# A change to a kernel

A Trainium2 kernel in raw Bass. Each change is traced through the code before it is run; then its result is given, and at the end why.

## The inputs

From the reference program:

~~~python
kernel_name = 'mk_xattn_ffn_d1_seqx_r4_c658c3'
~~~

The reference program's inputs, by name, type and shape:

~~~text
x: float32 [2, 512, 512]
ctx_2048: float32 [2, 1024, 512]
mask_BxSxS2_ff0: float32 [2, 512, 1024]
L0_xattn_wq: float32 [512, 512]
L0_xattn_bq: float32 [512]
L0_xattn_wk: float32 [512, 512]
L0_xattn_bk: float32 [512]
L0_xattn_wv: float32 [512, 512]
L0_xattn_bv: float32 [512]
L0_xattn_wo: float32 [512, 512]
L0_xattn_bo: float32 [512]
L0_ffn_wq_gate: int32 [1408, 512]
L0_ffn_s_gate: float32 [1408]
L0_ffn_wq_up: int32 [1408, 512]
L0_ffn_s_up: float32 [1408]
L0_ffn_wq_down: int32 [512, 1408]
L0_ffn_s_down: float32 [512]
~~~

## The kernel

This version passes the check below. Parts that the changes do not touch are left out, as marked.

~~~python
from contextlib import ExitStack
import concourse.bass as bass
from concourse import mybir
P = 128
ALU = mybir.AluOpType
ACT = mybir.ActivationFunctionType
F32 = mybir.dt.float32
F32R = mybir.dt.float32r
BF16 = mybir.dt.bfloat16
I32 = mybir.dt.int32
AX_X = mybir.AxisListType.X
AX_XY = mybir.AxisListType.XY
LN_EPS = 1e-5
# ... lines 14 to 18 left out
def xattn_ffn(nc, x, ctx_t, mask, wq, wk_t, wv_t, wo, bq, bk, bv, bo,
              w_gate, w_up, w_down, s_gate, s_up, s_down, out):
    B, N, C = x.shape
    NB, _, CC, LB = ctx_t.shape
    L = mask.shape[2]
    H = 16
    D = C // H
    NT = N // P
    OT = C // P
    LC = L // P
    HG = P // D
    G = B * OT
    HT = w_gate.shape[0]
    BLK = L // LB
    INV_SQRT_D = float(D) ** -0.5
# ... lines 34 to 40 stand in the diff
    q_hi_d = nc.dram_tensor("q_hi_d", [B, C, N], F32, kind="Internal").ap()
    q_lo_d = nc.dram_tensor("q_lo_d", [B, C, N], F32, kind="Internal").ap()
    v_d = nc.dram_tensor("v_d", [B, L, C], F32, kind="Internal").ap()
    with ExitStack() as ctx:
        def sb(name, shape, dt, scope=None):
            return (scope or ctx).enter_context(nc.sbuf_tensor(name, shape, dt))
        def sem(name):
            return ctx.enter_context(nc.semaphore(name))
        ps = ctx.enter_context(nc.psum_tensor("ps", [P, 8, 512], F32))
        ident = sb("ident", [P, P], F32)
        ident_b = sb("ident_b", [P, P], BF16)
        ones = sb("ones", [P, D], F32)
        x_sb = sb("x_sb", [P, B * NT, C], F32)
        o_sb = sb("o_sb", [P, B * NT, C], F32)
        wo_t = sb("wo_t", [P, CC, C], BF16)
        swo_bc = sb("swo_bc", [P, C], F32)
        sgate = sb("sgate", [P, HT], F32)
        sup = sb("sup", [P, HT], F32)
        bk_c = sb("bk_c", [P, OT], F32)
        bq_c = sb("bq_c", [P, OT], F32)
        bqs = sb("bqs", [P, OT], F32)
        swq = sb("swq", [P, OT], F32)
# ... lines 63 to 68 stand in the diff
        qmx = sb("qmx", [P, 6, NT], F32)
        qsc = sb("qsc", [P, 6, NT], F32)
        qin = sb("qin", [P, 6, NT], F32)
        eps_c = sb("eps_c", [P, 1], F32)
        mask_sum = sb("mask_sum", [P, B * NT], F32)
        mflag = sb("mflag", [P, 1], F32)
        mflag_r = sb("mflag_r", [1, 1], F32)
        mflag_i = sb("mflag_i", [1, 1], I32)
        neg_m = sb("neg_m", [P, 2, NT, HG], F32)
# ... lines 78 to 83 stand in the diff
        v_gr[0] = sb("v_gr0", [P, LC, P], F32)
        y_a = o_sb[:, 0:NT, :]
        w_row = o_sb[:, NT:2 * NT, :]
        with ExitStack() as a:
            c_hi, c_lo = [None] * 2, [None] * 2
            c_hi[0] = sb("c_hi0", [P, CC, LB], F32R, a)
            c_lo[0] = sb("c_lo0", [P, CC, LB], F32R, a)
            raw = sb("raw", [P, RAW, LB], F32, a)
            c_hi[1] = sb("c_hi1", [P, CC, LB], F32R, a)
# ... lines 93 to 101 stand in the diff
            bv_bc = sb("bv_bc", [P, C], F32, a)
            bo_bc = sb("bo_bc", [P, C], F32, a)
            mask_abs = sb("mask_abs", [P, L], BF16, a)
            qb_a = sb("qb_a", [P, 2, NT, C], BF16, a)
        with ExitStack() as a:
            for i in range(1, SLOTS):
                k_st[i] = sb(f"k_st{i}", [P, HG, L], F32R, a)
# ... lines 109 to 114 left out
            mask_sb[1] = sb("mask_sb1", [P, NT, L], F32, a)
        qb_c = mask_sb[0][:, 0, :].bitcast(BF16).rearrange("p (t c) -> p t c", c=C)
        qo_t = mask_sb[0][:, 1, :].bitcast(BF16).rearrange("p (c n) -> p c n", n=N)
        xn2 = mask_sb[0][:, 2:4, :].rearrange("p t (u c) -> p (t u) c", c=C)
        with ExitStack() as a:
# ... lines 120 to 129 left out
        w_gu = [[k_st[0][:, k, 512 * i:512 * i + 512] for k in range(2)] for i in range(2)]
        w_dn = [k_st[0][:, 2, 512 * i:512 * i + 512] for i in range(2)] + [late[:, 0, i, :] for i in range(2)]
        h_hi = [k_st[0][:, 3, N * i:N * i + N] for i in range(2)] + [late[:, 1, i, :] for i in range(2)]
# ... lines 133 to 137 left out
        d_x = [sem(f"d_x{b}") for b in range(B)]
        d_bias = sem("d_bias")
        d_w_row = sem("d_w_row")
        d_mask = [sem(f"d_mask{b}") for b in range(B)]
        consts = sem("consts")
        dve_order = sem("dve_order")
        hi_done = sem("hi_done")
        lo_done = sem("lo_done")
# ... lines 146 to 155 stand in the diff
        q_rounded = sem("q_rounded")
        q_turned_act = sem("q_turned_act")
        q_turned_dve = sem("q_turned_dve")
        scale_row_done = sem("scale_row_done")
        qf_ready = sem("qf_ready")
        mask_seen = sem("mask_seen")
        flag_ready = sem("flag_ready")
# ... lines 163 to 165 left out
        krows = sem("krows")
# ... lines 167 to 194 left out
        h_hi_done = sem("h_hi_done")
        h_lo_done = sem("h_lo_done")
        h_lo_last = sem("h_lo_last")
        down_done = sem("down_done")
        rows_full = sem("rows_full")
        out_mul = sem("out_mul")
# ... lines 201 to 207 stand in the diff
        ONE_BANK = ("S", "F")
        WQ_SET, X_SET, WO_SET, O_SET = 0, 1, 3, 4
        fills, emptied, count, holds = {}, {}, [0] * 8, {}
        reads = dict.fromkeys("KVTSQF", 0)
        turn = 0
        for kind, n, bank0 in PROJ:
            for j in range(1 if kind in ONE_BANK else 4):
# ... lines 215 to 220 left out
                half = (reads["T"] - 1) // 4 * 2 + j % 2 + 1
                emptied[key] = {
                    "K": (k_lo_done, reads["K"] + reads["Q"]),
                    "V": (v_copied, reads["V"]),
                    "T": (q_turned_act if j < 2 else q_turned_dve, half),
                    "S": (scale_row_done, reads["S"]),
                    "Q": (k_lo_done, reads["K"] + reads["Q"]),
                    "F": (flag_ready, 2),
# ... lines 229 to 234 left out
        item_of_ctx = [1, 3, 4, 5]
        item_of_w = [0, 2]
        def chunks_of(*items):
            return [k for k, (n, _c) in enumerate(CHUNKS) if n in items]
        def split_target(k):
            (kind, n), c = ITEMS[CHUNKS[k][0]], CHUNKS[k][1]
# ... lines 241 to 247 stand in the diff
        def quad(g, lc):
            return LC * g + lc
        AHEAD = 6
        PER_STEP = UNITS // LC
        ROWS_LC = (UNITS - AHEAD) // PER_STEP
        SET = 4
# ... lines 254 to 269 left out
        def attention_over(engine):
            engine.wait_ge(pv_done, LC * G)
            for half in range(2):
                engine.wait_ge(*added[G * LC - 1, half])
        PLACES = [("tile", 0), ("output",)] + [("tile", n) for n in range(1, B * HT)]
        for kind, j, before in (("O", 0, 4), ("O", 2, 5), ("W", 0, 6), ("W", 2, 7), ("N", 0, 10), ("N", 2, 10)):
# ... lines 276 to 281 left out
        def ring_of_step(g, lc):
            ahead = [divmod(UNITS * (g + 1) + AHEAD + PER_STEP * lc + i, UNITS) for i in range(PER_STEP)]
            units = [("M", of, u) for of, u in ahead if of < G]
            rows = [("R", g + 1)] if lc == ROWS_LC and g + 1 < G else []
            turned = [("T", g - 1)] if lc == TURN_LC and g >= 1 else []
            return units, rows, turned, [("tail", *TAIL_AT[g, lc])] if (g, lc) in TAIL_AT else []
        RING = [("M", 0, u) for u in range(UNITS)]
        RING += [("R", 0)] + [("M", 1, u) for u in range(AHEAD)]
# ... lines 290 to 299 left out
        def ring_banks(key):
            if key == ("T", G - 1):
# ... lines 302 to 305 left out
        def ring_emptied(key):
            kind, g = key[:2]
            if kind == "M":
# ... lines 309 to 331 left out
                    added[q, half] = (added_dve if who else added_pool, adds[who])
                    if q % SET == 1:
                        added[q - 1, half] = added[q, half]
        def score_bank(lc, j):
            return 4 + (HG * lc + j) % 3
        def unit(u):
# ... lines 338 to 353 stand in the diff
            def load_chunks(ks):
                for k in ks:
                    n, c = CHUNKS[k]
                    kind, i = ITEMS[n]
                    if k >= RAW:
                        sp.wait_ge(lo_done, k - RAW + 1)
# ... lines 360 to 365 left out
            sp.dma_start(w_row, wq.rearrange("(t p) c -> p t c", p=P)).then_inc(d_w_row, 16)
# ... lines 367 to 369 left out
            load_x(0)
            load_chunks(chunks_of(2))
            sp.dma_start(bv_bc[:, :], bv.partition_broadcast(P)).then_inc(d_bias, 16)
            sp.dma_start(bo_bc[:, :], bo.partition_broadcast(P)).then_inc(d_bias, 16)
            sp.dma_start(sgate[:, :], s_gate).then_inc(d_bias, 16)
            sp.dma_start(sup[:, :], s_up).then_inc(d_bias, 16)
# ... lines 376 to 393 stand in the diff
                        sp.dma_start(dst[b, P * j:P * j + P, col:col + 512],
# ... lines 395 to 409 stand in the diff
                    sp.dma_start(stack[i][D * s:D * s + D, :, :].bitcast(F32),
                                 src[b, rows, :].rearrange("(h p) n -> p h n", p=D)).then_inc(d_kqg[i], 16)
            def load_k(g):
                load_stack(g, k_st, (k_hi_d, k_hi_d, k_lo_d))
            def load_q(g):
                load_stack(g, q_st, (q_hi_d, q_lo_d, q_hi_d))
            def load_v(g):
                b, rows, i = g // OT, slice(P * (g % OT), P * (g % OT) + P), g % SLOTS
                sp.dma_start(v_gr[i][:, :, :],
                             v_d[b, :, rows].rearrange("(t p) d -> p t d", p=P)).then_inc(d_vg[i], 16)
            def load_rows(g):
                sp.wait_ge(m_rows_act, g + 1)
                for j in range(HG):
# ... lines 423 to 436 stand in the diff
            stored()
            load_q(0)
            load_v(0)
            store_kq("K", 2)
            for key in (("K", 2, 3), ("V", 2, 3)):
# ... lines 442 to 446 left out
            store_kq("Q", 1)
            store_kq("K", 3)
# ... lines 449 to 452 left out
            sp.wait_ge(krows, 1)
            for i in range(1, SLOTS):
                sp.dma_start(k_st[i][3 * D:3 * D + 1, :, :].bitcast(F32),
                             k_st[0][3 * D:3 * D + 1, :, :].bitcast(F32)).then_inc(d_ones, 16)
# ... lines 457 to 460 left out
            sp.dma_start(mask_sb[1][:, :, :],
                         mask[1].rearrange("(t p) l -> p t l", p=P)).then_inc(d_mask[1], 16)
# ... lines 463 to 483 left out
            for n in range(B * HT):
# ... lines 485 to 491 left out
            sp.wait_ge(d_out, 16 * B * NT)
        @block.tensor
        def _(pe):
# ... lines 495 to 499 left out
            def split_product(kind, n, by_chunk, ahead):
                i = n % 2
                item = max(item_of_ctx[n], item_of_w[0 if kind == "K" else 1])
                def product(c, j):
                    bank = fill((kind, n, j)) if c == 0 else fills[kind, n, j][0]
                    cols = slice(P * j, P * j + P)
                    if kind == "K":
# ... lines 507 to 521 left out
                else:
                    pe.wait_ge(lo_done, CHUNKS.index((item, CC - 1)) + 1)
                    for j in range(4):
                        units = iter(units_of_tile.get((kind, n, j), ()))
# ... lines 526 to 533 left out
            def project(steps, ahead=None):
                for kind, n, _bank in steps:
                    if kind in "KV":
                        split_product(kind, n, n < 2, ahead)
                    elif kind == "T":
                        pe.wait_ge(q_rounded, n + 1)
                        for j in range(4):
                            bank = fill((kind, n, j))
                            dst = ps[:, bank, :].bitcast(BF16)
                            for c in range(CC):
                                mm = pe.transpose(dst[:, P * c:P * c + P], qb_a[:, n % 2, j, P * c:P * c + P],
                                                  ident_b[:, :])
                            mm.then_inc(full[bank], 1)
                    elif kind == "S":
# ... lines 548 to 553 left out
                    elif kind == "Q":
                        pe.wait_ge(q_turned_act, 2 * (X_SET + n + 1))
                        pe.wait_ge(q_turned_dve, 2 * (X_SET + n + 1))
                        for j in range(4):
                            bank = fill((kind, n, j))
                            for c in range(CC):
                                mm = pe.matmul(ps[:, bank, :], wq_t[:, c, P * j:P * j + P], qx_t[:, c, :],
                                               start=(c == 0), stop=(c == CC - 1))
                            mm.then_inc(full[bank], 1)
            def mask_flag(key):
                pe.wait_ge(flag_ready, 1)
                bank = fill(("F", 0, 0))
                pe.transpose(ps[0:1, bank, 0:P], mflag[:, 0:1], ident[:, :]).then_inc(full[bank], 1)
            pe.wait_ge(consts, 7)
            project(PROJ[:FIRST], mask_flag)
            pe.wait_ge(flag_ready, 2)
            masked = pe.value_load(mflag_i[0:1, 0:1], min_val=0, max_val=1)
            def sums(g):
                bank, _ = ring_banks(("U", g))
                for k in range(LC // SET):
# ... lines 574 to 576 left out
                    for j in range(HG):
                        mm = pe.matmul(ps[D * j:D * j + D, bank, :], ones[:, :],
# ... lines 579 to 581 left out
            def turn_output(g):
                pe.wait_ge(ot_copied, g + 1)
                pe.wait_ge(sum_copied, g + 1)
                for bank, src in zip(ring_banks(("T", g)), (ot_sb, sm_sb)):
# ... lines 586 to 589 left out
            def tail_content(b, kind, j, bank):
                if kind == "O":
                    pe.wait_ge(q_rounded, O_SET + b + 1)
                elif kind == "W":
# ... lines 594 to 597 left out
                for c in range(CC):
                    if kind == "O":
                        dst = ps[:, bank, :].bitcast(BF16)
                        mm = pe.transpose(dst[:, P * c:P * c + P], qb_c[:, j, P * c:P * c + P], ident_b[:, :])
                    elif kind == "W":
# ... lines 603 to 607 left out
            def attention(with_mask):
# ... lines 609 to 617 left out
                def max_unit(g, u):
                    j, nt = unit(u)
                    for lh, bank in enumerate(ring(("M", g, u))):
                        mm = pe.matmul(ps[:, bank, :], q_st[g % SLOTS][0:3 * D, j, P * nt:P * nt + P],
                                       k_st[g % SLOTS][0:3 * D, j, 512 * lh:512 * lh + 512],
                                       start=True, stop=not with_mask)
                        if with_mask:
                            if (g, u, lh) == (OT, 0, 0):
                                pe.wait_ge(d_mask[1], 32)
                            mm = pe.matmul(ps[:, bank, :], ident[:, :],
                                           mask_sb[g // OT][:, nt, 512 * lh:512 * lh + 512],
# ... lines 629 to 636 left out
                def scores(g, lc, heads):
                    for j in heads:
# ... lines 639 to 641 left out
                        elif g >= 1:
                            pe.wait_ge(exp_done, HG * LC * g)
                        bank = score_bank(lc, j)
                        rows = 3 * D if with_mask else 3 * D + 1
                        mm = pe.matmul(ps[:, bank, :], k_st[g % SLOTS][0:rows, j, P * lc:P * lc + P],
                                       q_st[g % SLOTS][0:rows, j, :], start=True, stop=not with_mask)
                        if with_mask:
                            for nt in range(NT):
                                part = ps[:, bank, P * nt:P * nt + P]
                                pe.matmul(part, mask_sb[g // OT][:, nt, P * lc:P * lc + P], ident[:, :],
# ... lines 652 to 655 left out
                def weighted_values(g, lc):
# ... lines 657 to 662 left out
                    for j in range(HG):
                        mm = pe.matmul(ps[D * j:D * j + D, OUT_BANK, :], v_gr[g % SLOTS][:, lc, D * j:D * j + D],
# ... lines 665 to 678 left out
                for g in range(G):
                    if g == 0:
                        pe.wait_ge(krows, 1)
                    elif g < SLOTS:
# ... lines 683 to 739 left out
            def operands(n):
                pe.wait_ge(wd_done, n + 1)
                if n == B * HT - 1:
# ... lines 743 to 764 left out
            for p, (kind, *what) in enumerate(PLACES):
                if kind == "tile":
                    n = what[0]
                    gate_up(n)
                    if LAG <= n < B * HT - DEEP + LAG:
# ... lines 770 to 772 left out
                elif kind == "output":
# ... lines 774 to 778 left out
            down(B * HT - DEEP)
            for nt in range(NT):
                for n in range(B * HT - DEEP + 1, B * HT):
# ... lines 782 to 786 left out
        def _(act):
            def split_hi(ks):
                for k in ks:
                    act.wait_ge(d_raw[k % RAW], 16 * (k // RAW + 1))
                    kind, n = ITEMS[CHUNKS[k][0]]
                    if kind == "c" and n >= 2:
                        products_done(act, ("K", n - 2, 3))
                        products_done(act, ("V", n - 2, 3))
                    act.activation(split_target(k)[0], raw[:, k % RAW, :], ACT.Copy).then_inc(hi_done, 1)
            def content(key):
                bank, n = fills[key]
                act.wait_ge(full[bank], n)
                return bank
            def scale_rows(s, src, dst):
                act.wait_ge(q_scale, s + 1)
                for t in range(NT):
                    ins = act.activation(dst(t), src(t), ACT.Copy, scale=qin[:, s, t:t + 1])
                ins.then_inc(q_scaled, 1)
            def copy_turned(kind, s, n, dst):
                if s == X_SET + 1:
                    content(("Q", 0, 3))
                for j in (0, 1):
                    bank = content((kind, n, j))
# ... lines 810 to 836 stand in the diff
                act.wait_ge(m_full, g + 1)
                bank, _ = ring_banks(("R", g))
                if g >= 1:
                    act.wait_ge(d_rows, 16 * HG * g)
                act.activation(m_row[:, :], ps[0:HG, bank, :], ACT.Copy).then_inc(m_rows_act, 1)
            def v_tiles(n):
                for j in range(4):
# ... lines 844 to 852 stand in the diff
                rows = y_a if s in (X_SET, X_SET + 1) else w_row
                scale_rows(s, lambda t: rows[:, t, :], lambda t: rows[:, t, :])
            split_hi(chunks_of(0, 1, 2))
            scale_set(WQ_SET)
# ... lines 857 to 874 stand in the diff
            copy_turned("T", 2, 2, qx_t)
            kq_tiles("Q", 1)
            copy_turned("T", 3, 3, wo_t)
            kq_tiles("K", 3)
            v_tiles(3)
            def exps(g, lc, j):
# ... lines 881 to 926 left out
            def tail_part(b, kind, j, bank):
                if kind == "O" and b == 1 and j < 2:
                    copy_turned_output(j, bank)
                elif kind == "N":
                    copy_norm(b, j, bank)
            projections_over(act)
            for g in range(G):
                for lc in range(LC):
                    for j in range(HG):
# ... lines 936 to 938 left out
                        elif g >= 1 and (lc, j) == (SUM_LC, HG - 1):
# ... lines 940 to 950 left out
            for p, (kind, *what) in enumerate(PLACES):
# ... lines 952 to 967 left out
                elif n >= 2:
# ... lines 969 to 974 left out
        def _(dve):
            order = [0]
            def then(ins):
                order[0] += 1
                ins.then_inc(dve_order, 1)
                dve.wait_ge(dve_order, order[0])
            def content(key):
                bank, n = fills[key]
                dve.wait_ge(full[bank], n)
                return bank
            def split_lo(ks):
                for k in ks:
                    dve.wait_ge(hi_done, k + 1)
                    hi, lo = split_target(k)
                    dve.tensor_tensor(lo, raw[:, k % RAW, :], hi.bitcast(F32), ALU.subtract).then_inc(lo_done, 1)
            def statistics(b, tiles=range(NT)):
# ... lines 991 to 1001 stand in the diff
                    then(dve.scalar_tensor_tensor(rt[:, b, :], rs[:, b, :], -0.5, rs[:, b, :], ALU.mult, ALU.mult))
                    then(dve.tensor_tensor(rt[:, b, :], rt[:, b, :], ve[:, b, :], ALU.mult))
                    then(dve.scalar_tensor_tensor(rs[:, b, :], rt[:, b, :], 1.5, rs[:, b, :], ALU.add, ALU.mult))
            def normalise(b, dst):
                for t in range(NT):
                    ins = dve.tensor_scalar(dst[:, t, :], x_sb[:, NT * b + t, :], mv[:, b, t, 0:1],
                                            rs[:, b, t:t + 1], ALU.subtract, ALU.mult)
                    if dst is xn2:
                        ins.then_inc(xn2_done, 1)
                    elif t == NT - 1:
                        then(ins)
            def steps(s, src):
                then(dve.tensor_reduce(qmx[:, s, :], src, AX_X, ALU.max, apply_absolute_value=True))
                steps_from_largest(s)
            def largest(s, src, t):
                then(dve.tensor_reduce(qmx[:, s, t:t + 1], src[:, t, :], AX_X, ALU.max, apply_absolute_value=True))
            def steps_from_largest(s):
                then(dve.tensor_scalar(qsc[:, s, :], qmx[:, s, :], 1.0 / QMAX, QUANT_EPS, ALU.mult, ALU.max))
                dve.reciprocal(qin[:, s, :], qsc[:, s, :]).then_inc(q_scale, 1)
            def round_rows(s, src, dst, before):
                dve.wait_ge(q_scaled, s + 1 if s < O_SET else s)
                then(dve.tensor_scalar(src, src, -QMAX, ROUND, ALU.max, ALU.add))
                if before and before[0] == "T":
                    content(before)
                elif before:
                    dve.wait_ge(tail_full, tail_count(0, *before))
                dve.tensor_scalar(dst, src, -ROUND, QMAX, ALU.add, ALU.min).then_inc(q_rounded, 1)
            def copy_turned(kind, s, n, dst):
                if s == X_SET + 1:
                    content(("Q", 0, 3))
                for j in (2, 3):
                    bank = content((kind, n, j))
                    dve.tensor_copy(dst[:, :, P * j:P * j + P],
                                    ps[:, bank, 0:256].bitcast(BF16).rearrange("p (c n) -> p c n", c=CC)
# ... lines 1036 to 1042 stand in the diff
                                         ALU.add, ALU.subtract).then_inc(k_lo_done, 1)
            def k_tile(n, j):
                low_part(content(("K", n, j)), bk_c[:, j:j + 1])
            def q_tiles(n):
                for j in range(4):
                    bank = content(("Q", n, j))
                    dve.scalar_tensor_tensor(ps[:, bank, :], ps[:, bank, :], swq[:, j:j + 1], sx_bc[:, :],
                                             ALU.mult, ALU.mult).then_inc(qf_ready, 1)
                for j in range(4):
                    low_part(fills["Q", n, j][0], bqs[:, j:j + 1])
            def scale_row(s, dst):
                key = ("S", s, 0)
                bank = content(key)
                dve.tensor_copy(dst[:, :], ps[:, bank, :]).then_inc(scale_row_done, 1)
                dve.wait_ge(*emptied[key])
            def maxima(units):
                for _m, g, u in units:
                    j, nt = unit(u)
                    bank, _ = ring_banks(("M", g, u))
                    dve.wait_ge(max_full, UNITS * g + u + 1)
                    dve.tensor_reduce(neg_m[:, g % 2, nt, j:j + 1], ps[:, bank:bank + 2, :], AX_XY, ALU.max,
                                      negate=True).then_inc(max_read, 1)
            split_lo(chunks_of(0, 1))
            dve.wait_ge(d_w_row, 16)
            steps(WQ_SET, w_row)
# ... lines 1068 to 1073 stand in the diff
                k_tile(0, j)
            round_rows(WQ_SET, w_row, qb_a[:, 0, :, :], None)
            inverse_std(0)
            normalise(0, y_a)
            steps(X_SET, y_a)
            dve.tensor_scalar(swq[:, :], qsc[:, WQ_SET, :], INV_SQRT_D, None, ALU.mult)
# ... lines 1080 to 1110 stand in the diff
                maxima(units_of_tile.get(("V", 2, j), ()))
            copy_turned("T", 2, 2, qx_t)
            scale_row(X_SET + 1, sx_bc)
            q_tiles(1)
            copy_turned("T", 3, 3, wo_t)
            scale_row(WO_SET, swo_bc)
            for j in range(4):
                maxima(units_of_tile["K", 3, j])
                k_tile(3, j)
            for j in range(4):
                maxima(key for key in units_of_tile.get(("V", 3, j), ()) if key[0] == "M")
            def normalise_output(g):
# ... lines 1123 to 1126 left out
                then(dve.reciprocal(rsum[:, :].rearrange("p (t h) -> p t h", h=HG),
                                    ps[:, ring_banks(("T", g))[1], :].rearrange("p (t h d) -> p t h d", t=NT, h=HG)[:, :, :, 0]))
                dve.tensor_tensor(
                    o_sb[:, NT * b:NT * b + NT, P * hg:P * hg + P].rearrange("p t (h d) -> p t h d", d=D),
                    ps[:, ring_banks(("T", g))[0], :].rearrange("p (t h d) -> p t h d", t=NT, d=D),
                    rsum[:, :].rearrange("p (t h) -> p t h", h=HG).unsqueeze(3).to_broadcast([P, NT, HG, D]),
                    ALU.mult).then_inc(o_done, 1)
            def residual(b, t, bank):
                n = NT * b + t
                dve.wait_ge(tail_full, tail_count(b, "W", t))
                then(dve.scalar_tensor_tensor(ps[:, bank, :], ps[:, bank, :], qsc[:, O_SET + b, t:t + 1],
                                              swo_bc[:, :], ALU.mult, ALU.mult))
                dve.tensor_tensor(x_sb[:, n, :], x_sb[:, n, :], ps[:, bank, :], ALU.add).then_inc(x1_done, 1)
            def copy_turned_output(b, j, bank):
# ... lines 1141 to 1143 left out
                dst = qo_t[:, :, P * j:P * j + P]
                src = ps[:, bank, 0:256].bitcast(BF16).rearrange("p (c n) -> p c n", c=CC)
                if b == 0:
                    ins = dve.tensor_scalar(dst, src, -QMAX, QMAX, ALU.max, ALU.min)
                else:
                    ins = dve.tensor_copy(dst, src)
# ... lines 1150 to 1155 left out
            def tail_part(b, kind, j, bank):
                if kind == "O" and (b == 0 or j >= 2):
                    copy_turned_output(b, j, bank)
                elif kind == "W":
                    residual(b, j, bank)
                elif kind == "N":
                    subtract_norm(b, j, bank)
            def convert(n, parts):
# ... lines 1164 to 1166 left out
                elif 2 not in parts:
                    dve.wait_ge(u_full, n - 1)
                elif n >= DEEP:
# ... lines 1170 to 1173 left out
                for k in parts:
                    ins = dve.tensor_scalar(w_dn[n % DEEP] if k == 2 else w_gu[i][k], w_int[:, i, k, :],
                                            -ZERO_POINT, None, ALU.add)
                ins.then_inc(wd_done if 2 in parts else wg_done, 1)
            def add(q):
# ... lines 1179 to 1188 left out
                dve.tensor_tensor(total, former, p_t[:, q % 4, 0:2, :], ALU.add).then_inc(added_dve, 1)
            for g in range(G):
                for lc in range(LC):
# ... lines 1192 to 1195 left out
                    if quad(g, lc) >= 2:
                        add(quad(g, lc) - 2)
# ... lines 1198 to 1202 left out
                        largest(O_SET, o_sb, LARGEST_AT[g, lc])
                    elif (g, lc) == (OT + 1, 1):
                        steps_from_largest(O_SET)
                    elif (g, lc) == (G - 2, LC - 1):
                        dve.wait_ge(x1_done, 2)
                        statistics(0, (0, 1))
# ... lines 1209 to 1215 stand in the diff
                        convert(0, (0, 1))
                        convert(0, (2,))
                    elif (g, lc) == (G - 1, LC - 1):
                        add(G * LC - 2)
                        add(G * LC - 1)
                        convert(1, (0, 1))
                        convert(1, (2,))
            def scale_rows_out(b, t):
                if t < NT - 1:
                    dve.wait_ge(rows_full, (NT - 1) * b + t + 1)
                else:
                    dve.wait_ge(down_done, HT if b == 0 else B * HT - DEEP + 2)
                if b >= 1:
                    dve.wait_ge(d_out, 16 * NT * b)
                dve.tensor_tensor(tmp[:, t, :], ps[:, 4 + t, :], sdn_bc[:, :], ALU.mult).then_inc(out_mul, 1)
            def add_rows_out(b, t):
                n = NT * b + t
                dve.wait_ge(out_mul, n + 1)
                dve.tensor_tensor(tmp[:, t, :], tmp[:, t, :], x_sb[:, n, :], ALU.add).then_inc(out_ready, 1)
            for p, (kind, *what) in enumerate(PLACES):
                if kind == "output":
                    normalise_output(G - 1)
                    dve.wait_ge(o_done, G)
                    steps(O_SET + 1, o_sb[:, NT:2 * NT, :])
# ... lines 1240 to 1246 left out
                if 2 <= n + 1 < B * HT:
# ... lines 1248 to 1252 left out
                dve.scalar_tensor_tensor(hf[i], ps[:, 2 + p % 2, :], sup[:, t:t + 1], sg[i],
                                         ALU.mult, ALU.mult).then_inc(hf_done, 1)
                if 2 <= n + 1 < B * HT:
# ... lines 1256 to 1260 left out
                elif n == HT + LAG:
                    for r in range(NT):
                        add_rows_out(0, r)
                if n == ROUND_AFTER:
                    round_rows(O_SET + 1, o_sb[:, NT:2 * NT, :], qb_c, ("O", NT - 1))
                elif n == STATISTICS_AFTER:
# ... lines 1267 to 1273 stand in the diff
            dve.wait_ge(h_hi_done, B * HT)
            dve.tensor_tensor(h_lo[k], hf[i], h_hi[k].bitcast(F32), ALU.subtract).then_inc(h_lo_last, 1)
            for r in range(NT):
                scale_rows_out(1, r)
                add_rows_out(1, r)
        @block.gpsimd
        def _(pool):
# ... lines 1281 to 1283 left out
            for i in range(2):
                pool.memset(rounds[:, i:i + 1], (ROUND, -ROUND)[i]).then_inc(consts, 1)
            pool.wait_ge(consts, 5)
            for m in (ident, ident_b):
                pool.affine_select(out=m[:, :], in_=m[:, :], compare_op=ALU.not_equal, fill=1.0, base=0,
                                   pattern=[[-1, P]], channel_multiplier=1).then_inc(consts, 1)
# ... lines 1290 to 1296 stand in the diff
                for t in range(NT):
# ... lines 1298 to 1308 stand in the diff
            bias_v(3)
            for key in (("K", 2, 3), ("V", 2, 3)):
                products_done(pool, key)
            pool.wait_ge(v_biased, 4 * NB)
            projections_over(pool)
            for q in range(G * LC):
                for half in range(2):
# ... lines 1316 to 1320 left out
                    elif q > TOTALS * SET:
# ... lines 1322 to 1325 left out
                    pool.tensor_tensor(total, former, p_t[:, q % 4, hs, :],
                                       ALU.add).then_inc(added_pool, 1)
            for n in range(B * HT - 1):
# ... lines 1329 to 1332 left out
                elif n >= 2:
# ... lines 1334 to 1336 left out
def kernel(x, ctx_2048, mask_BxSxS2_ff0, L0_xattn_wq, L0_xattn_bq, L0_xattn_wk, L0_xattn_bk, L0_xattn_wv,
# ... lines 1338 to 1345 left out
    def columns(v):
        return v.reshape(-1, P).T
# ... lines 1348 to 1350 left out
    arrays = {
        "x": x,
        "ctx_t": block_rows(ctx.reshape(-1, c_dim).T, 512),
        "mask": mask_BxSxS2_ff0,
        "wq": L0_xattn_wq,
        "wk_t": np.asarray(L0_xattn_wk).T.reshape(c_dim // P, P, c_dim),
        "wv_t": np.asarray(L0_xattn_wv).T.reshape(c_dim // P, P, c_dim),
# ... lines 1358 to 1362 left out
        "w_gate": block_rows(np.asarray(L0_ffn_wq_gate).T, P).reshape(hid // P, P, c_dim),
        "w_up": block_rows(np.asarray(L0_ffn_wq_up).T, P).reshape(hid // P, P, c_dim),
        "w_down": np.asarray(L0_ffn_wq_down).T.reshape(hid // P, P, c_dim),
# ... lines 1366 to 1377 left out
~~~

## The check

Each version is built for the chip and then run in the instruction-level simulator with its race detector on. The run must end, and the outputs must be finite and agree with the reference within bounds. A version can fail by a data race, a semaphore race, a deadlock, NaN or inf, wrong values, a read of memory that it has not written, or a refusal by the build. The simulator fills memory that was never written with NaN and refuses most reads of bytes that still belong to an earlier tile.

## Change 1, to the kernel above

~~~diff
--- before.py
+++ after.py
@@ -34,7 +34,7 @@
     SLOTS = 3
     TOTALS = 3
     RAW = 4
-    STAGE = 4
+    KQ_STAGE, V_STAGE = 7, 4
     assert (B, N, C, L, CC, LB, HG) == (2, 512, 512, 1024, 4, 512, 4)
     k_hi_d = nc.dram_tensor("k_hi_d", [B, C, L], F32, kind="Internal").ap()
     k_lo_d = nc.dram_tensor("k_lo_d", [B, C, L], F32, kind="Internal").ap()
@@ -63,6 +63,7 @@
         bn6 = sb("bn6", [P, NT, 6], F32)
         mv = sb("mv", [P, B, NT, 2], F32)
         ve = sb("ve", [P, B, NT], F32)
+        sd = sb("sd", [P, B, NT], F32)
         rounds = sb("rounds", [P, 2], F32)
         rs = sb("rs", [P, B, NT], F32)
         rt = sb("rt", [P, B, NT], F32)
@@ -78,6 +79,8 @@
         m_row = sb("m_row", [HG, N], F32R)
         rsum = sb("rsum", [P, NT * HG], F32)
         mask_sb = [sb("mask_sb0", [P, NT, L], F32), None]
+        with ExitStack() as a:
+            mask_hold = sb("mask_hold", [P, NT, L], F32, a)
         k_st, q_st, v_gr = [None] * SLOTS, [None] * SLOTS, [None] * SLOTS
         k_st[0] = sb("k_st0", [P, HG, L], F32R)
         q_st[0] = sb("q_st0", [P, HG, N], F32R)
@@ -93,9 +96,9 @@
             c_lo[1] = sb("c_lo1", [P, CC, LB], F32R, a)
             w_hi = [sb(f"w_hi{i}", [P, CC, C], F32R, a) for i in range(2)]
             w_lo = [sb(f"w_lo{i}", [P, CC, C], F32R, a) for i in range(2)]
-            kq_hi = sb("kq_hi", [P, STAGE, 512], F32R, a)
-            kq_lo = sb("kq_lo", [P, STAGE, 512], F32R, a)
-            v_st = sb("v_st", [P, STAGE, 512], F32, a)
+            kq_hi = sb("kq_hi", [P, KQ_STAGE, 512], F32R, a)
+            kq_lo = sb("kq_lo", [P, KQ_STAGE, 512], F32R, a)
+            v_st = sb("v_st", [P, V_STAGE, 512], F32, a)
             qx_t = sb("qx_t", [P, CC, N], BF16, a)
             wq_t = sb("wq_t", [P, CC, C], BF16, a)
             sx_bc = sb("sx_bc", [P, N], F32, a)
@@ -146,10 +149,12 @@
         full = [sem(f"full{k}") for k in range(8)]
         k_hi_done = sem("k_hi_done")
         k_lo_done = sem("k_lo_done")
-        d_kq = [sem(f"d_kq{i}") for i in range(STAGE)]
+        d_kq = [sem(f"d_kq{i}") for i in range(KQ_STAGE)]
         v_copied = sem("v_copied")
         v_biased = sem("v_biased")
-        d_v = [sem(f"d_v{i}") for i in range(STAGE)]
+        d_v = [sem(f"d_v{i}") for i in range(V_STAGE)]
+        var_ready = sem("var_ready")
+        std_ready = sem("std_ready")
         o_scaled = sem("o_scaled")
         q_scale = sem("q_scale")
         q_scaled = sem("q_scaled")
@@ -201,7 +206,7 @@
         out_ready = sem("out_ready")
         d_out = sem("d_out")
         PROJ = [("K", 0, 0), ("V", 0, 4), ("K", 1, 0), ("V", 1, 4), ("T", 0, 0), ("T", 1, 4),
-                ("S", 1, 0), ("Q", 0, 0), ("F", 0, 0), ("K", 2, None)]
+                ("S", 1, 0), ("Q", 0, 0), ("F", 0, 7), ("K", 2, None)]
         FIRST = len(PROJ)
         PROJ += [(kind, n, None) for kind, n in (("V", 2), ("T", 2), ("S", 2), ("Q", 1),
                                                  ("T", 3), ("S", 3), ("K", 3), ("V", 3))]
@@ -241,7 +246,7 @@
             hi, lo = (w_hi[n], w_lo[n]) if kind == "w" else (c_hi[n % 2], c_lo[n % 2])
             return hi[:, c, :], lo[:, c, :]
         UNITS = HG * NT
-        units_of_tile = {("K", 2, 3): [("F",)], ("V", 2, 2): [("M", 0, 0), ("M", 0, 1)], ("V", 2, 3): [("M", 0, 2), ("M", 0, 3)]}
+        units_of_tile = {("K", 2, 0): [("F",)], ("V", 2, 2): [("M", 0, 0), ("M", 0, 1)], ("V", 2, 3): [("M", 0, 2), ("M", 0, 3)]}
         units_of_tile |= {("K", 3, j): [("M", 0, 3 * j + 4 + i) for i in range(3)] for j in range(4)}
         units_of_tile |= {("V", 3, 1): [("R", 0), ("M", 1, 0)], ("V", 3, 2): [("M", 1, 1), ("M", 1, 2)],
                           ("V", 3, 3): [("M", 1, 3), ("M", 1, 4), ("M", 1, 5)]}
@@ -338,16 +343,17 @@
             return divmod(u, NT)
         def products_done(engine, key):
             engine.wait_ge(full[fills[key][0]], fills[key][1])
-        def tiles_in_slot(i, n):
-            return (n - i + STAGE - 1) // STAGE
+        def wait_stored(engine, kq_tiles, v_tiles):
+            for i in range(KQ_STAGE):
+                engine.wait_ge(d_kq[i], 32 * ((kq_tiles - i + KQ_STAGE - 1) // KQ_STAGE))
+            for i in range(V_STAGE):
+                engine.wait_ge(d_v[i], 16 * ((v_tiles - i + V_STAGE - 1) // V_STAGE))
         def projections_over(engine):
             for key in (("V", 3, 3), ("T", WO_SET, 3), ("S", WO_SET, 0)):
                 products_done(engine, key)
             engine.wait_ge(xb_done, B)
             engine.wait_ge(q_turned_dve, 2 * (WO_SET + 1))
-            for i in range(STAGE):
-                engine.wait_ge(d_kq[i], 32 * tiles_in_slot(i, 4 * (NB + B)))
-                engine.wait_ge(d_v[i], 16 * tiles_in_slot(i, 4 * NB))
+            wait_stored(engine, 4 * (NB + B), 4 * NB)
         block = ctx.enter_context(nc.Block())
         @block.sync
         def _(sp):
@@ -376,18 +382,15 @@
             load_chunks(chunks_of(3))
             load_x(1)
             load_chunks(chunks_of(4))
-            def load_mask(b):
-                if b == 0:
-                    sp.wait_ge(mask_seen, NT)
-                sp.dma_start(mask_sb[0][:, :, :],
-                             mask[b].rearrange("(t p) l -> p t l", p=P)).then_inc(d_mask[b], 16)
+            def load_mask(b, dst):
+                sp.dma_start(dst[:, :, :], mask[b].rearrange("(t p) l -> p t l", p=P)).then_inc(d_mask[b], 16)
             counts = {"kq": 0, "v": 0}
             def store_kq(kind, n):
                 hi_d, lo_d = (k_hi_d, k_lo_d) if kind == "K" else (q_hi_d, q_lo_d)
                 b = n // BLK if kind == "K" else n
                 col = (n % BLK) * LB if kind == "K" else 0
                 for j in range(4):
-                    i = counts["kq"] % STAGE
+                    i = counts["kq"] % KQ_STAGE
                     counts["kq"] += 1
                     sp.wait_ge(k_lo_done, counts["kq"])
                     for src, dst in ((kq_hi, hi_d), (kq_lo, lo_d)):
@@ -395,15 +398,13 @@
                                      src[:, i, :].bitcast(F32)).then_inc(d_kq[i], 16)
             def store_v(n):
                 for j in range(4):
-                    i = counts["v"] % STAGE
+                    i = counts["v"] % V_STAGE
                     counts["v"] += 1
                     sp.wait_ge(v_biased, counts["v"])
                     row = (n % BLK) * LB + P * j
                     sp.dma_start(v_d[n // BLK, row:row + P, :], v_st[:, i, :]).then_inc(d_v[i], 16)
             def stored():
-                for i in range(STAGE):
-                    sp.wait_ge(d_kq[i], 32 * tiles_in_slot(i, counts["kq"]))
-                    sp.wait_ge(d_v[i], 16 * tiles_in_slot(i, counts["v"]))
+                wait_stored(sp, counts["kq"], counts["v"])
             def load_stack(g, stack, parts):
                 b, rows, i = g // OT, slice(P * (g % OT), P * (g % OT) + P), g % SLOTS
                 for s, src in enumerate(parts):
@@ -423,14 +424,15 @@
                     sp.dma_start(q_st[g % SLOTS][3 * D:3 * D + 1, j, :].bitcast(F32),
                                  m_row[j:j + 1, :].bitcast(F32)).then_inc(d_rows, 16)
             store_kq("K", 0)
-            load_mask(1)
+            load_mask(0, mask_sb[0])
+            load_mask(1, mask_hold)
             sp.wait_ge(q_rounded, 1)
             sp.dma_start(w_row, wo.rearrange("(t p) c -> p t c", p=P)).then_inc(d_w_row, 16)
             store_v(0)
             store_kq("K", 1)
-            load_mask(0)
             load_chunks(chunks_of(5))
             stored()
+            sp.wait_ge(mask_seen, B * NT)
             load_k(0)
             store_v(1)
             store_kq("Q", 0)
@@ -810,27 +812,30 @@
                     act.activation(dst[:, :, P * j:P * j + P],
                                    ps[:, bank, 0:256].bitcast(BF16).rearrange("p (c n) -> p c n", c=CC),
                                    ACT.Copy).then_inc(q_turned_act, 1)
-            def sum_mask(b):
+            def std(b):
+                act.wait_ge(var_ready, b + 1)
+                act.activation(sd[:, b, :], ve[:, b, :], ACT.Sqrt).then_inc(std_ready, 1)
+            def sum_mask(b, tiles):
                 act.wait_ge(d_mask[b], 16)
                 for t in range(NT):
                     if mask_written[0]:
                         act.wait_ge(mask_seen, mask_written[0])
-                    act.activation(mask_abs[:, :], mask_sb[0][:, t, :], ACT.Abs,
+                    act.activation(mask_abs[:, :], tiles[:, t, :], ACT.Abs,
                                    accum_out=mask_sum[:, NT * b + t:NT * b + t + 1]).then_inc(mask_seen, 1)
                     mask_written[0] += 1
             mask_written = [0]
             counts = {"kq": 0, "v": 0}
-            def kq_tiles(kind, n):
-                for j in range(4):
+            def kq_tiles(kind, n, tiles=range(4)):
+                for j in tiles:
                     bank = content((kind, n, j))
                     if kind == "K":
                         bias = bk_c[:, j:j + 1]
                     else:
                         act.wait_ge(qf_ready, 4 * n + j + 1)
                         bias = bqs[:, j:j + 1]
-                    i = counts["kq"] % STAGE
-                    if counts["kq"] >= STAGE:
-                        act.wait_ge(d_kq[i], 32 * (counts["kq"] // STAGE))
+                    i = counts["kq"] % KQ_STAGE
+                    if counts["kq"] >= KQ_STAGE:
+                        act.wait_ge(d_kq[i], 32 * (counts["kq"] // KQ_STAGE))
                     act.activation(kq_hi[:, i, :], ps[:, bank, :], ACT.Identity, bias=bias).then_inc(k_hi_done, 1)
                     counts["kq"] += 1
             def copy_rows(g):
@@ -844,9 +849,9 @@
                     if (n, j) == (3, 2):
                         copy_rows(0)
                     bank = content(("V", n, j))
-                    i = counts["v"] % STAGE
-                    if counts["v"] >= STAGE:
-                        act.wait_ge(d_v[i], 16 * (counts["v"] // STAGE))
+                    i = counts["v"] % V_STAGE
+                    if counts["v"] >= V_STAGE:
+                        act.wait_ge(d_v[i], 16 * (counts["v"] // V_STAGE))
                     act.activation(v_st[:, i, :], ps[:, bank, :], ACT.Copy).then_inc(v_copied, 1)
                     counts["v"] += 1
             def scale_set(s):
@@ -857,18 +862,21 @@
             split_hi(chunks_of(3))
             act.wait_ge(d_bias, 6 * 16)
             kq_tiles("K", 0)
+            std(0)
+            v_tiles(0)
             scale_set(X_SET)
-            v_tiles(0)
             kq_tiles("K", 1)
+            std(1)
             split_hi(chunks_of(4))
-            sum_mask(1)
+            sum_mask(0, mask_sb[0])
+            sum_mask(1, mask_hold)
             v_tiles(1)
             copy_turned("T", 0, 0, wq_t)
             copy_turned("T", 1, 1, qx_t)
+            kq_tiles("Q", 0)
+            kq_tiles("K", 2, (0, 1))
             scale_set(X_SET + 1)
-            kq_tiles("Q", 0)
-            sum_mask(0)
-            kq_tiles("K", 2)
+            kq_tiles("K", 2, (2, 3))
             scale_set(WO_SET)
             split_hi(chunks_of(5))
             v_tiles(2)
@@ -991,11 +999,20 @@
                 for t in tiles:
                     ins = dve.bn_stats(bn6[:, t, :], x_sb[:, NT * b + t, :])
                 then(ins)
-            def inverse_std(b):
+            def variance(b):
                 for t in range(NT - 1):
                     dve.bn_aggr(mv[:, b, t, :], bn6[:, t, :])
                 then(dve.bn_aggr(mv[:, b, NT - 1, :], bn6[:, NT - 1, :]))
-                then(dve.tensor_scalar(ve[:, b, :], mv[:, b, :, 1], LN_EPS, None, ALU.add))
+                return dve.tensor_scalar(ve[:, b, :], mv[:, b, :, 1], LN_EPS, None, ALU.add)
+            def inverse_std(b):
+                dve.wait_ge(std_ready, b + 1)
+                then(dve.reciprocal(rs[:, b, :], sd[:, b, :]))
+                then(dve.tensor_tensor(rt[:, b, :], rs[:, b, :], rs[:, b, :], ALU.mult))
+                then(dve.tensor_tensor(rt[:, b, :], rt[:, b, :], ve[:, b, :], ALU.mult))
+                then(dve.tensor_scalar(rt[:, b, :], rt[:, b, :], -0.5, 1.5, ALU.mult, ALU.add))
+                then(dve.tensor_tensor(rs[:, b, :], rs[:, b, :], rt[:, b, :], ALU.mult))
+            def inverse_std_by_steps(b):
+                then(variance(b))
                 then(dve.tensor_scalar(rs[:, b, :].bitcast(I32), ve[:, b, :].bitcast(I32), -0.5, float(RSQRT_SEED),
                                        ALU.mult, ALU.add))
                 for _ in range(3):
@@ -1036,7 +1053,7 @@
                                     ).then_inc(q_turned_dve, 1)
             counts = {"kq": 0}
             def low_part(bank, bias):
-                i = counts["kq"] % STAGE
+                i = counts["kq"] % KQ_STAGE
                 counts["kq"] += 1
                 dve.wait_ge(k_hi_done, counts["kq"])
                 dve.scalar_tensor_tensor(kq_lo[:, i, :], ps[:, bank, :], bias, kq_hi[:, i, :].bitcast(F32),
@@ -1068,6 +1085,7 @@
             split_lo(chunks_of(2))
             dve.wait_ge(d_x[0], 16)
             statistics(0)
+            variance(0).then_inc(var_ready, 1)
             split_lo(chunks_of(3))
             dve.wait_ge(d_bias, 6 * 16)
             for j in range(4):
@@ -1080,31 +1098,32 @@
             then(dve.tensor_scalar(bqs[:, :], bq_c[:, :], INV_SQRT_D, None, ALU.mult))
             dve.wait_ge(d_x[1], 16)
             statistics(1)
+            variance(1).then_inc(var_ready, 1)
             round_rows(X_SET, y_a, qb_a[:, 1, :, :], None)
             for j in range(4):
                 k_tile(1, j)
             split_lo(chunks_of(4))
+            copy_turned("T", 0, 0, wq_t)
+            copy_turned("T", 1, 1, qx_t)
+            scale_row(X_SET, sx_bc)
+            dve.wait_ge(mask_seen, B * NT)
+            then(dve.tensor_reduce(mflag[:, :], mask_sum[:, :], AX_X, ALU.max))
+            dve.tensor_scalar(mflag[:, :], mflag[:, :], 0.0, None, ALU.is_gt).then_inc(flag_ready, 1)
             inverse_std(1)
             dve.wait_ge(q_rounded, X_SET + 1)
             normalise(1, y_a)
-            copy_turned("T", 0, 0, wq_t)
-            copy_turned("T", 1, 1, qx_t)
-            scale_row(X_SET, sx_bc)
+            q_tiles(0)
+            bank = content(("F", 0, 0))
+            then(dve.tensor_reduce(mflag_r[:, :], ps[0:1, bank, 0:P], AX_X, ALU.max))
+            dve.tensor_copy(mflag_i[:, :], mflag_r[:, :]).then_inc(flag_ready, 1)
             steps(X_SET + 1, y_a)
-            q_tiles(0)
+            for j in range(2):
+                k_tile(2, j)
+            dve.wait_ge(d_w_row, 32)
+            steps(WO_SET, w_row)
             round_rows(X_SET + 1, y_a, qb_a[:, 0, :, :], ("T", 0, 3))
-            dve.wait_ge(mask_seen, B * NT)
-            then(dve.tensor_reduce(mflag[:, :], mask_sum[:, :], AX_X, ALU.max))
-            dve.tensor_scalar(mflag[:, :], mflag[:, :], 0.0, None, ALU.is_gt).then_inc(flag_ready, 1)
-            for j in range(4):
+            for j in range(2, 4):
                 k_tile(2, j)
-                if j == 1:
-                    dve.wait_ge(d_w_row, 32)
-                    steps(WO_SET, w_row)
-                elif j == 2:
-                    bank = content(("F", 0, 0))
-                    then(dve.tensor_reduce(mflag_r[:, :], ps[0:1, bank, 0:P], AX_X, ALU.max))
-                    dve.tensor_copy(mflag_i[:, :], mflag_r[:, :]).then_inc(flag_ready, 1)
             split_lo(chunks_of(5))
             round_rows(WO_SET, w_row, qb_a[:, 1, :, :], ("T", 1, 3))
             for j in range(4):
@@ -1209,7 +1228,7 @@
                     elif (g, lc) == (G - 1, 0):
                         dve.wait_ge(x1_done, NT * 1)
                         statistics(0, (2, 3))
-                        inverse_std(0)
+                        inverse_std_by_steps(0)
                     elif (g, lc) == (G - 1, 1):
                         normalise(0, xn2)
                     elif (g, lc) == (G - 1, LC - 2):
@@ -1267,7 +1286,7 @@
                     dve.wait_ge(x1_done, NT * 2)
                     statistics(1)
                 elif n == NORMALISE_AFTER:
-                    inverse_std(1)
+                    inverse_std_by_steps(1)
                     dve.wait_ge(tail_full, tail_count(0, "N", NT - 1))
                     normalise(1, xn2)
             i, k = (B * HT - 1) % 2, (B * HT - 1) % DEEP
@@ -1290,7 +1309,7 @@
             def bias_v(n):
                 for j in range(4):
                     pool.wait_ge(v_copied, 4 * n + j + 1)
-                    i = j % STAGE
+                    i = j % V_STAGE
                     pool.tensor_tensor(v_st[:, i, :], v_st[:, i, :], bv_bc[:, :], ALU.add).then_inc(v_biased, 1)
             def add_bo(b):
                 pool.wait_ge(q_scale, X_SET + b + 1)
@@ -1298,11 +1317,13 @@
                     ins = pool.tensor_tensor(x_sb[:, NT * b + t, :], x_sb[:, NT * b + t, :], bo_bc[:, :], ALU.add)
                 ins.then_inc(xb_done, 1)
             pool.wait_ge(consts, 7)
-            pool.memset(k_st[0][3 * D:3 * D + 1, :, :].bitcast(F32), 1.0).then_inc(krows, 1)
-            pool.wait_ge(krows, 1)
             pool.wait_ge(d_bias, 6 * 16)
             bias_v(0)
             bias_v(1)
+            pool.wait_ge(mask_seen, B * NT)
+            pool.wait_ge(v_biased, 4 * 2)
+            pool.memset(k_st[0][3 * D:3 * D + 1, :, :].bitcast(F32), 1.0).then_inc(krows, 1)
+            pool.wait_ge(krows, 1)
             add_bo(0)
             bias_v(2)
             add_bo(1)
~~~

### Trace

1. Hunks in order.
 - `STAGE` splits into `KQ_STAGE, V_STAGE = 7, 4`.
 - `sd` is added. `mask_hold` (16 KiB) is allocated in a scope that closes before `k_st0`.
 - `kq_hi`/`kq_lo` grow to 7 slots. Semaphores `var_ready` and `std_ready` are new, and `d_kq` has 7 members.
 - F moves from PSUM bank 0 to 7, and from tile ("K",2,3) to ("K",2,0).
 - `wait_stored` replaces `tiles_in_slot`.
 - Mask 0 goes to `mask_sb[0]` and mask 1 to `mask_hold`, with no wait between them. SP waits `mask_seen` 8 before `load_k(0)`.
 - ACT gains `std`, and its v, scale, mask, Q and K2 work is reordered.
 - DVE splits `inverse_std` and reorders flag, normalise, steps and K2. `inverse_std_by_steps` keeps the old form.
 - Pool's `k_st[0]` row memset moves after `bias_v(1)`.

2. Space. D = 32, HG = 4. The large persistent tensors are `x_sb` 16, `o_sb` 16, `wo_t` 4, `swo_bc` 2, `m_row` 2, `mask_sb0` 16, `k_st0` 16, `q_st0` 8 and `v_gr0` 4, which is 84 KiB. The projection scope has c 32, raw 8, w 32, kq 28, `v_st` 8, `qx_t` 4, `wq_t` 4, `sx_bc` 2, `bv_bc` and `bo_bc` 4, `mask_abs` 2 and `qb_a` 8, which is 132 KiB. The total is 216 KiB plus about 2 KiB of small tensors. The Trainium skill's SBUF page gives 224 KiB active, about 208 KiB once descriptor scratch is reserved. Is the scratch reserved here? The attention scope shows `k_st1..2` 32, `mask_sb1` 16 and, by their indexing, two more q and v slots at 24 and a four-slot, four-head `p_t` of about 32. That is 104 KiB beside the 84, before three running totals (probably 24) and the turned-output buffers. Those declarations are left out, but the uses point to about 216 KiB in the passing version too. Refusal stays a risk and is not shown.

3. `mask_hold` against `k_st0`. Both are 4·1024·4 = 16 KiB, and the second starts where the first did. The writer is the SP load on `d_mask[1]`; the reader is `sum_mask(1, mask_hold)` after `d_mask[1]` 16. The new owners are `load_k(0)` on partitions 0–95, behind `sp.wait_ge(mask_seen, B * NT)`, and Pool's memset of partition 96, behind the same wait. ACT increments `mask_seen` 4 + 4 times, so 8 means all reads are done. That orders the overlay. `d_mask[1]` reaches 32 only with the `mask_sb[1]` load, issued much later; PE's wait for 32 still matches.

4. Does the late memset starve anyone? `krows` is awaited by SP before the `d_ones` copies and by PE at g = 0, both after the projections. Pool reaches it after `v_copied` 8, and ACT makes that in `v_tiles(1)` after both mask sums. No awaited producer depends on `krows`.

5. Slots, kq. ACT tile 7 goes to slot 0 and waits `d_kq[0]` 32 (tile 0 stored). Tile 8 (Q0) takes slot 1 at 32, tile 14 slot 0 at 64 (tile 7), and tile 15 slot 1 at 64 (tile 8, Q0's first). DVE writes `kq_lo` only after `k_hi_done`, hence after ACT's wait. SP's first `stored()` has 8 tiles: slot 0 gives (8+6)//7 = 2 → 64, slot 1 gives 13//7 = 1 and slot 6 gives 8//7 = 1. At 12 tiles slot 4 gives 14//7 = 2 (tiles 4 and 11). At 24 tiles slot 0 gives 30//7 = 4 and slot 3 gives 27//7 = 3. These counts are exact. V keeps 4 slots, so Pool's `j % V_STAGE` holds.

6. Square-root path. `variance(b)` reads `mv` after `then` on the last `bn_aggr`, and its result signals `var_ready`. ACT waits b+1, writes `sd` and signals `std_ready`. DVE waits b+1 before `reciprocal`. `ve` is read again on DVE after that, so its write has completed. The arithmetic is r(1.5 − 0.5·ve·r²), one Newton step, which repairs the table error of Sqrt. Each step is wrapped in `then`. `bn6` is rewritten by `statistics(1)` only after the `then` that closed the aggregation.

7. Early deadlock check. DVE signals `var_ready` 1 before chunks 3, and ACT needs it after `kq_tiles("K", 0)`. DVE's `k_tile(0, j)` needs only those K tiles. DVE then waits `std_ready` 1, which ACT gives next. ACT's `v_tiles(0)` uses fresh slots, then `scale_set(X_SET)` waits `q_scale` 2 from DVE's `steps(X_SET)`. DVE signals `var_ready` 2 before rounding X, and ACT's `std(1)` follows K1. Chunks 4 need `lo_done` of chunks 3 and products of K0 and V0, all earlier. This stretch advances.

8. Middle deadlock check. ACT's masks depend on SP loads placed after `store_kq("K", 0)`. `v_tiles(1)` waits `d_v` 16 from `store_v(0)`. DVE copies T0 and T1, takes the scale row, waits `mask_seen` 8 and signals `flag_ready` 1. PE finishes Q0 and reaches `mask_flag` inside K2 tile 0. ACT's `kq_tiles("Q", 0)` follows `qf_ready`, given by `q_tiles(0)`, and DVE's low parts follow `k_hi_done` 9–12. DVE then reads F and signals `flag_ready` 2. ACT's K2 tiles 0 and 1 precede its wait for `q_scale` 3, and DVE runs `steps(X_SET + 1)` before `k_tile(2, 0)`. DVE's `round_rows(X_SET + 1)` waits `q_scaled` 3, which ACT gives after those two tiles. No cycle appears.

9. Bank 7. T1's tile 3 held it and is emptied by DVE's `q_turned_dve`. F's emptied pair is `(flag_ready, 2)`. Does K2 reach bank 7 before F is issued? The choice for `None` is left out. In the old code F sat in bank 0, ahead of K2 in `PROJ` but issued inside K2 tile 3, so K2 had to avoid bank 0; banks 4–7 fit that. Tile 3 then takes 7 after F, and its fill waits `flag_ready` 2. PE issues F during tile 0, in list order for that bank.

10. `y_a`, `w_row` and x. `normalise(1, y_a)` follows `q_rounded` 2, whose producer follows ACT's scaling. `q_tiles(0)` uses set WQ and `sx_bc` from X_SET, not overwritten until `scale_row(X_SET + 1)`. Pool's `add_bo(1)` waits `q_scale` 3, now after the closed normalise. `steps(WO_SET, w_row)` keeps `d_w_row` 32. `qb_a[:, 0]` is rewritten after T0's last product.

11. Completion counts. `k_lo_done` order remains K0, K1, Q0, K2, matching `PROJ`. `mask_sum` columns use `NT * b`, so the reversed mask order changes nothing. The end-phase calls use `inverse_std_by_steps`, the former body with `then(variance(b))`.

12. Weighing. No printed line gives a race, cycle or wrong number. The riskiest new access is `load_k(0)` and the memset over `mask_hold`, closed by the waits for `mask_seen` 8. What remains uncertain is the 216 KiB total and K2's unseen bank choice. The forecast is a pass.

Verdict before the run: it passes the check (chance of passing: 80 in 100).

### Result

The version passed the check.

## Why change 1 passed

A near version failed with a data race:

~~~text
RaceCondition: Serialization hazard (Pool instruction with Q7 core 6 writing SBUF partitions 96-111 then Pool instruction with Q7 core 0 writing SBUF partitions 96-111): the earlier instruction is Pool instruction #20 and engine Pool is only synchronized with Pool instructions through #16 when the current instruction issues; two Q7 cores both reading, or both writing, the same 16 SBUF partitions at the same time can corrupt data and hang the Pool engine (seen on trn2 hardware). Make the Pool engine wait for the earlier instruction's completion before it issues the current one.
Earlier instruction:
[cut]
~~~

From that version to this one:

~~~diff
--- before.py
+++ after.py
@@ -1322,4 +1322,5 @@
             bias_v(1)
             pool.wait_ge(mask_seen, B * NT)
+            pool.wait_ge(v_biased, 4 * 2)
             pool.memset(k_st[0][3 * D:3 * D + 1, :, :].bitcast(F32), 1.0).then_inc(krows, 1)
             pool.wait_ge(krows, 1)
~~~

The riskiest place is Pool's moved row memset. `bias_v(1)` ends with `tensor_tensor` on all 128 partitions, where Q7 core 6 writes 96–111. The memset `k_st[0][3 * D:3 * D + 1, :, :]` starts at partition 3·32 = 96, and Pool's cores are counted from the operand's start, so core 0 writes there. Consecutive Pool instructions are no barrier between cores (skill page); the hazard of two cores on one 16-partition group is the message's rule.

`pool.wait_ge(v_biased, 4 * 2)` closes it: `bias_v(0)` and `bias_v(1)` give 4 + 4 increments, so 8 means all have completed. Without that line the near version failed: core 6, then core 0, on 96–111, Pool synchronised through #16 while the earlier instruction is #20. Likely #20 is the eighth bias add and #16 the fourth, since ACT's V tile 7 waits for the store of V tile 3. `mask_seen` 8 cannot help, as ACT finishes the mask sums before `v_tiles(1)`. In the old kernel the memset stood directly behind `pool.wait_ge(consts, 7)`, before any bias add. `pool.wait_ge(krows, 1)` orders the memset with what follows.

The overlay of `mask_hold` by `k_st0` is held by the waits for `mask_seen` 8 on SP and Pool.

On a chip. No chip run of this version is shown, and a pass in the simulator leaves that open.

The trace in hindsight. The forecast was right, but the Pool neighbours were not examined: steps 3 and 4 follow the memset through `mask_seen` and `krows`, and no step mentions `pool.wait_ge(v_biased, 4 * 2)`. Step 3 does close the overlay risk. Step 12 calls the memset over `mask_hold` closed by the waits for `mask_seen` 8, which is true of the overlay only: the near version had the same Pool wait and failed at that memset.

Step 4 is false in "No awaited producer depends on `krows`": Pool itself waits for it before `add_bo(0)` and `bias_v(2)`, whose `xb_done` and `v_biased` others await. No cycle follows, since `krows` needs only earlier work.

The slot counts in step 5 recount correctly. Step 2's attention total and step 9's choice of K2 banks rested on left-out lines; the pass shows only that the tensors fit in this build and that the bank choice raised no fault in this simulator run; it confirms neither figure.

To carry over. When a Pool instruction whose operand starts at a nonzero partition is moved behind full-height Pool work, recount its Q7 cores from that start and look, between the two, for a Pool wait that covers the earlier Pool instruction's completion or for an explicit drain.
